# Prologue, first step and drain step rescheduled across the tensor, scalar and vector engines, with the weight staging area re-laid out

A Trainium2 kernel in raw Bass, reviewed for correctness before it was run.

## The reference

~~~python
import numpy as np
import jax
import jax.numpy as jnp
def _softmax(x, axis=-1):
    return jax.nn.softmax(x, axis=axis)
def _gelu(x):
    return jax.nn.gelu(x, approximate=True)
def _silu(x):
    return jax.nn.silu(x)
def _sigmoid(x):
    return jax.nn.sigmoid(x)
def _layernorm(x, axis=-1, eps=1e-5):
    m = jnp.mean(x, axis=axis, keepdims=True)
    v = jnp.var(x, axis=axis, keepdims=True)
    return (x - m) / jnp.sqrt(v + eps)
def _scatter_add(tgt, idx, src, axis=0):
    return tgt.at[idx].add(src)
def _segment_sum(src, seg, n):
    return jax.ops.segment_sum(src, seg, n)
kernel_name = 'mk_conv_seq_d1_conv_nhwc64_566d78'
def setup_inputs(seed: int = 0):
    np.random.seed(seed)
    _w = jnp.asarray
    def _rec_inputs():
        import jax
        import jax.numpy as jnp
        _gk = jax.random.key(seed)
        x = 7.22e-05 + 1 * jax.random.normal(jax.random.fold_in(_gk, 1), (8, 128, 128, 64), jnp.float32)
        return x
    x = _rec_inputs()
    def _L0_conv_setup():
        import jax, jax.numpy as jnp
        import numpy as np
        KR = 3
        def _neighborhood(x):
            B, H, W, C = x.shape
            xp = jnp.pad(x, ((0, 0), (1, 1), (1, 1), (0, 0)))
            views = [xp[:, 1 + i:1 + i + H, 1 + j:1 + j + W, :] for i in (-1, 0, 1) for j in (-1, 0, 1)]
            return jnp.stack(views, axis=3)
        def _conv(x, w, b):
            return jax.lax.conv_general_dilated(x, w, window_strides=(1, 1), padding='SAME', dimension_numbers=('NHWC', 'HWIO', 'NHWC')) + b
        key = jax.random.key(seed)
        ks = jax.random.split(key, 10)
        B, H, W, D = (8, 128, 128, 64)
        g = lambda k, shape, fan: jax.random.normal(k, shape, jnp.float32) * np.float32(1.0 / np.sqrt(fan))
        return {'x': jax.random.normal(ks[0], (B, H, W, D), jnp.float32), 'Q_P': g(ks[1], (D, D), D), 'K_P': g(ks[2], (D, D), D), 'V_P': g(ks[3], (D, D), D), 'ff1_kernel': g(ks[4], (3, 3, D, D), 9 * D), 'ff1_bias': jax.random.normal(ks[5], (D,), jnp.float32) * 0.01, 'ff2_kernel': g(ks[6], (3, 3, D, 2 * D), 9 * D), 'ff2_bias': jax.random.normal(ks[7], (2 * D,), jnp.float32) * 0.01, 'ff3_kernel': g(ks[8], (3, 3, 2 * D, D), 9 * 2 * D), 'ff3_bias': jax.random.normal(ks[9], (D,), jnp.float32) * 0.01}
    _L0_conv_all = _L0_conv_setup()
    _L0_conv_in = {k: v for k, v in _L0_conv_all.items() if k in ('Q_P', 'K_P', 'V_P', 'ff1_kernel', 'ff1_bias', 'ff2_kernel', 'ff2_bias', 'ff3_kernel', 'ff3_bias', )}
    del _L0_conv_all
    return {
        "x": x,
        "L0_conv_Q_P": _L0_conv_in["Q_P"],
        "L0_conv_K_P": _L0_conv_in["K_P"],
        "L0_conv_V_P": _L0_conv_in["V_P"],
        "L0_conv_ff1_kernel": _L0_conv_in["ff1_kernel"],
        "L0_conv_ff1_bias": _L0_conv_in["ff1_bias"],
        "L0_conv_ff2_kernel": _L0_conv_in["ff2_kernel"],
        "L0_conv_ff2_bias": _L0_conv_in["ff2_bias"],
        "L0_conv_ff3_kernel": _L0_conv_in["ff3_kernel"],
        "L0_conv_ff3_bias": _L0_conv_in["ff3_bias"],
    }
def reference(x, L0_conv_Q_P, L0_conv_K_P, L0_conv_V_P, L0_conv_ff1_kernel, L0_conv_ff1_bias, L0_conv_ff2_kernel, L0_conv_ff2_bias, L0_conv_ff3_kernel, L0_conv_ff3_bias):
    import jax
    import jax.numpy as jnp
    def _L0_conv_ref(x, Q_P, K_P, V_P, ff1_kernel, ff1_bias, ff2_kernel, ff2_bias, ff3_kernel, ff3_bias):
        import jax, jax.numpy as jnp
        import numpy as np
        KR = 3
        def _neighborhood(x):
            B, H, W, C = x.shape
            xp = jnp.pad(x, ((0, 0), (1, 1), (1, 1), (0, 0)))
            views = [xp[:, 1 + i:1 + i + H, 1 + j:1 + j + W, :] for i in (-1, 0, 1) for j in (-1, 0, 1)]
            return jnp.stack(views, axis=3)
        def _conv(x, w, b):
            return jax.lax.conv_general_dilated(x, w, window_strides=(1, 1), padding='SAME', dimension_numbers=('NHWC', 'HWIO', 'NHWC')) + b
        B, H, W, D = x.shape
        stk = _neighborhood(x)
        mask = _neighborhood(jnp.ones((B, H, W, 1), x.dtype))
        mask = mask[..., 0]
        q = jnp.einsum('bhwd,de->bhwe', x, Q_P)
        k = jnp.einsum('bhwkd,de->bhwke', stk, K_P)
        v = jnp.einsum('bhwkd,de->bhwke', stk, V_P)
        scores = jnp.einsum('bhwke,bhwe->bhwk', k, q) * mask
        alpha = jax.nn.softmax(scores, axis=-1)
        attn = jnp.einsum('bhwk,bhwke->bhwe', alpha, v)
        t = x + attn
        t_in = t
        t = jax.nn.relu(_conv(t, ff1_kernel, ff1_bias))
        t = jax.nn.relu(_conv(t, ff2_kernel, ff2_bias))
        t = jax.nn.relu(_conv(t, ff3_kernel, ff3_bias))
        return t_in + t
    def _gn(v, G=32, eps=1e-5):
        B_, H_, W_, C_ = v.shape
        g = v.reshape(B_, H_, W_, G, C_ // G)
        m = jnp.mean(g, axis=(1, 2, 4), keepdims=True)
        s = jnp.var(g, axis=(1, 2, 4), keepdims=True)
        return ((g - m) / jnp.sqrt(s + eps)).reshape(v.shape)
    def _ln_c(v, eps=1e-6):
        m = jnp.mean(v, axis=-1, keepdims=True)
        s = jnp.var(v, axis=-1, keepdims=True)
        return (v - m) / jnp.sqrt(s + eps)
    def _ln_t(v, eps=1e-5):
        m = jnp.mean(v, axis=-1, keepdims=True)
        s = jnp.var(v, axis=-1, keepdims=True)
        return (v - m) / jnp.sqrt(s + eps)
    def _to_tokens(v):
        B_, H_, W_, C_ = v.shape
        return v.reshape(B_, H_ * W_, C_)
    def _from_tokens(t, like):
        return t.reshape(like.shape)
    x = _L0_conv_ref(x, L0_conv_Q_P, L0_conv_K_P, L0_conv_V_P, L0_conv_ff1_kernel, L0_conv_ff1_bias, L0_conv_ff2_kernel, L0_conv_ff2_bias, L0_conv_ff3_kernel, L0_conv_ff3_bias)
    return x
_drawn_inputs = setup_inputs
def setup_inputs(seed=0):
    import zlib
    import numpy as np
    out = dict(_drawn_inputs(seed))
    spreads = {}
    factors = {'L0_conv_ff1_bias': 21.716, 'L0_conv_ff2_bias': 8.0, 'L0_conv_ff3_bias': 8.0}
    for name, (base, spread) in spreads.items():
        noise = np.random.default_rng([zlib.crc32(name.encode()), seed]).standard_normal(out[name].shape)
        drawn = base * np.exp(spread * noise) if base else spread * noise
        out[name] = jnp.asarray(drawn.astype(out[name].dtype))
    for name, factor in factors.items():
        out[name] = (out[name] * factor).astype(out[name].dtype)
    return out
~~~

## The kernel before

This version passed the check below.

Parts that the change does not touch are left out, as marked.

~~~python
from contextlib import ExitStack
import concourse.bass as bass
from concourse import mybir
import numpy as np
F32 = mybir.dt.float32
F32R = mybir.dt.float32r
BF16 = mybir.dt.bfloat16
ALU = mybir.AluOpType
ACT = mybir.ActivationFunctionType
AX_X = mybir.AxisListType.X
IMAGES, H, W, C = 8, 128, 128, 64
PAIRS = IMAGES // 2
BAND = 8
BANDS = H // BAND
STEPS = BANDS + 1
ALL_STEPS = PAIRS * STEPS
PATCH = 8
HALO = PATCH + 2
KEYS = HALO * HALO
PATCHES = W // PATCH
GROUP = 4
GROUPS = PATCHES // GROUP
HALF = PATCHES // 2
WP = W + 2
WT = W // 2
RP = BAND // 2
RUN = PAIRS * BANDS
LOADS = RUN + 1
FINAL = RUN + 1
FIRST = 0
DRAIN, LAST = BANDS, BANDS + 1
NEG = -3.0e38
FULL = slice(0, 128)
LOWER, UPPER = slice(0, C), slice(C, 128)
STREAMS = (2, 1, 0, 3)
PARTS = (slice(1, 3), slice(0, 4, 3))
CONV1, CONV3, ODD, EVEN = range(4)
FILLS = 12
ACT_READS, DVE_READS, RELUS = 5, 9, 3
# ... lines 40 to 43 left out
V, MIX, ASK = 1, 2, 3
def pairs1(k):
    return (0, 1) if k == DRAIN else (0, RP)
def pairs2(k):
    return (0, 1) if k == DRAIN else (0, RP)
def pairs3(k):
    return (0, 2) if k == LAST else (0, RP)
def pairs(which, k):
    return (pairs1, pairs3, pairs2, pairs2)[which](k)
def new_slots(which, k):
    return {CONV1: 1, ODD: 1, EVEN: 2}[which] if k == DRAIN else RP
def build(nc, x_bands, x_keys, qt2, kt, vbd, w1, w2, w3, b1, b2, b3, window, eye, eye16, out):
    with ExitStack() as ctx:
        def sb(name, shape, dt):
            return ctx.enter_context(nc.sbuf_tensor(name, shape, dt))
        def pb(name, shape):
            return ctx.enter_context(nc.psum_tensor(name, shape, F32))
        def sem(name):
            return ctx.enter_context(nc.semaphore(name))
# ... lines 63 to 68 left out
        w2l = sb("w2l", [128, 4, 4, 128], F32R)
        w3f = sb("w3f", [128, 4, 4, 128], F32)
        bias = sb("bias", [128, 3], F32)
        window_sb = sb("window_sb", [128, KEYS], BF16)
# ... lines 73 to 79 left out
        xk = sb("xk", [KEYS, PATCHES, 128], F32)
        first_xk = sb("first_xk", [KEYS, PATCHES, 128], F32)
        xr = sb("xr", [128, RP, 2, W], F32)
        rq = sb("rq", [128, PATCHES, C], F32)
        negmax = sb("negmax", [128, GROUPS, GROUP], F32)
        expsum = sb("expsum", [128, GROUPS, GROUP], F32)
        expinv = sb("expinv", [128, GROUPS, GROUP], F32)
        prob = sb("prob", [128, GROUPS, GROUP, KEYS], F32)
        probt = sb("probt", [KEYS, 2, 2, HALF, C], F32)
        y = sb("y", [128, PATCHES, C], F32)
        tf = sb("tf", [128, 2, RP, 2, WP], F32)
        kept = sb("kept", [128, 2, RP, 2, W], F32)
        relued = {w: sb(f"relued{w}", [128, RP, 2, WP], F32) for w in (CONV1, ODD, EVEN)}
        m2_sb = sb("m2_sb", [128, 2, RP, 2, WT], F32)
        size = RP * 2 * W
        work = sb("work", [128, 6 * size], F32)
        sums = [work[:, n * size:(n + 1) * size].rearrange("c (s i w) -> c s i w", s=RP, i=2) for n in range(4)]
        sums1 = work[:, 0:size].rearrange("c (n s i w) -> c n s i w", n=2, s=RP, i=2)
        du = work[:, 4 * size:6 * size].rearrange("c (s m i w) -> c s m i w", s=RP, m=4, i=2)
        dt = sb("dt", [128, RP + 1, 4, 2, WT], F32)
        duh = sb("duh", [128, RP + 1, 4, 2, WT], F32R)
        dul = sb("dul", [128, RP + 1, 4, 2, WT], F32R)
        dodd = sb("dodd", [128, RP + 2, 4, 2, WT], F32)
        deven = sb("deven", [128, RP + 1, 4, 2, WT], F32)
        xc_of, xs_of = [xc], [xs]
        for t, lo in ((deven, 1), (dodd, 2)):
            flat = t[:, lo:lo + RP].rearrange("c s m i w -> c (s m i w)")
            xc_of.append(flat[:, 0:HALO * WP].rearrange("c (r w) -> c r w", w=WP))
            xs_of.append(flat[:, HALO * WP:HALO * WP + BAND * W // 2].rearrange("c (r w) -> c r w", w=W // 2))
        d_new = {CONV1: du, ODD: dodd[:, 2:RP + 2], EVEN: deven[:, 1:RP + 1]}
        at = 0
        raws = []
        for slots in (2, 2, 4, 4):
            n = slots * 3 * 128
            raws.append(work[:, at:at + n].rearrange("c (s t n) -> c s t n", s=slots, t=3))
            at += n
        half1 = work[:, at:at + 512].rearrange("c (i s n) -> c i s n", i=2, s=2)
        half2, half3 = (work[:, at + n:at + n + 512].rearrange("c (s n) -> c s n", s=4) for n in (512, 1024))
        w2_mid = dodd[:].rearrange("c s m i w -> c (s m i w)")[:, 0:1024].rearrange("c (m s n) -> c m s n", m=2, s=4)
        conv_banks = pb("conv_banks", [128, 4, 512])
        side_banks = pb("side_banks", [128, 4, 512])
        near_banks, far_banks = side_banks[:, 0:2], side_banks[:, 2:4]
        r_banks, first_banks = conv_banks[:, 2:4], conv_banks[:, 0:2]
        score_banks = (far_banks, near_banks)
        def conv2_bank(which, j):
            return conv_banks[:, bank_of(which, j)] if j < 2 else side_banks[:, 2 * (which == EVEN) + j % 2]
        mask_in = sem("mask_in")
        const_in = sem("const_in")
        w1_in = sem("w1_in")
        w2_in = sem("w2_in")
        w3_in = sem("w3_in")
        w1_stage = [sem(f"w1{i}_stage") for i in range(2)]
        w2_stage = sem("w2_stage")
        w3_stage = sem("w3_stage")
        w1_ready = sem("w1_ready")
        w2_ready = sem("w2_ready")
        w3_ready = sem("w3_ready")
        zeroed = sem("zeroed")
        pool_zeroed = sem("pool_zeroed")
        qk_done = sem("qk_done")
        qk_ready = sem("qk_ready")
        xc_in = sem("xc_in")
        xk_in = sem("xk_in")
        xr_in = sem("xr_in")
        early_in = [sem(f"early{b}_in") for b in (1, 2)]
        first_xk_in = sem("first_xk_in")
        qk_in = sem("qk_in")
# ... lines 147 to 179 left out
        def schedule(eng, step):
# ... lines 181 to 191 left out
            for n, att in enumerate((ASK, MIX, V, 0)):
                G = RUN - 4 + n
# ... lines 194 to 216 left out
        def combine_weights(engine, wait, raw, mid, half, stage):
# ... lines 218 to 223 left out
            engine.tensor_scalar(mid, mid, 0.5, None, ALU.mult)
            engine.tensor_scalar(g2, g2, -1.0, None, ALU.mult).then_inc(stage, 1)
        def split_weights(engine, wait, raw, wh, wl, mid, stage):
            wait(stage, 3)
# ... lines 228 to 233 left out
            return last
        def whole_weights(engine, wait, raw, wf, half, stage):
            g0, g1, g2 = (raw[:, :, t] for t in range(3))
            engine.tensor_tensor(half, g0, g2, ALU.add).then_inc(stage, 1)
# ... lines 238 to 245 left out
        def _(sp):
# ... lines 247 to 253 left out
            def load_xr(b):
                for i in range(2):
                    for odd, rows in ((i, LOWER), (1 - i, UPPER)):
                        sp.dma_start(xr[rows, :, i],
                                     x_bands[b][i * C:i * C + C, 1 + odd:1 + BAND:2, 1:1 + W]).then_inc(xr_in, 16)
            def keep(to, at, par, lo):
                for i, rows, image in ((0, FULL, FULL), (1, LOWER, UPPER), (1, UPPER, LOWER)):
                    sp.dma_start(kept[rows, to, at:at + 2, i],
                                 tf[image, par, lo:lo + 2, i, 1:1 + W]).then_inc(carried, 16)
            def keep_first(to, par):
                keep(to, 2, par, 0)
            def keep_last(to, par):
                keep(to, 0, par, 2)
            load_xc(0)
            load_xs(0)
            load_xc(1, xc_of[1], early_in[0])
            load_xs(1, xs_of[1], early_in[0])
            sp.dma_start(raws[0], w1).then_inc(w1_in, 16)
            for rows, other in ((LOWER, UPPER), (UPPER, LOWER)):
                sp.dma_start(raws[1][rows], w1[other]).then_inc(w1_in, 16)
            load_xk(0, first_xk, first_xk_in)
            load_xc(2, xc_of[2], early_in[1])
            load_xs(2, xs_of[2], early_in[1])
            load_xr(0)
            sp.dma_start(raws[2], w2).then_inc(w2_in, 16)
            load_xk(1)
            sp.dma_start(raws[3], w3).then_inc(w3_in, 16)
            sp.wait_ge(scores_done, 8)
            load_xs(3)
# ... lines 283 to 289 left out
            def store(G, p, k):
# ... lines 291 to 296 left out
                else:
                    sp.dma_start(slots[:, bass.ds(first, hi - lo)], sums[CONV3][:, lo:hi]).then_inc(sent, 16)
            def step(G, p, k, b, par, att):
                if att >= V:
                    sp.wait_ge(t_ready, b + 1)
# ... lines 302 to 337 left out
        def _(pe):
            def await_r(b):
                pe.wait_ge(xc_in, b * 16 - 16)
                pe.wait_ge(xs_in, b * 32 - 32)
            def r_product(b, xc=xc, xs=xs):
                near, far = xc[:, 1:1 + BAND, 1:65], xs[:]
                for n, band, done, swap in ((0, near, r_done[0], False), (1, far, r_done[1], True)):
# ... lines 345 to 369 left out
            def turn(b, half):
                for a in range(HALF):
                    for n, rows in enumerate((LOWER, UPPER)):
                        last = nc.tensor.transpose(score_banks[half][0:KEYS, n, a * C:(a + 1) * C],
                                                   prob[rows, 2 * half + a // GROUP, a % GROUP], eye_sb[rows, rows])
                        if a == HALF - 1:
                            last.then_inc(turned, 1)
            def mix(b, half, banks=far_banks, xk=xk):
                if half == 0 and b is not FIRST:
                    pe.wait_ge(xk_in, b * 16)
# ... lines 380 to 394 left out
            def tap1(k, i, m, n, rows, o, s, start, stop):
# ... lines 396 to 404 left out
                if stop:
                    mm.then_inc(conv1_done, 1)
            def wholes(k, outer, first, ahead=None):
                for i in range(2):
                    for n, m in enumerate((0, 3) if outer else (2, 1)):
# ... lines 410 to 413 left out
            def quarters(k, outer, first):
                for n, m in enumerate((0, 3) if outer else (2, 1)):
                    for i, rows, o in ((0, LOWER, 0), (0, UPPER, 1), (1, UPPER, 0), (1, LOWER, 1)):
                        if o == 1 or k != DRAIN:
                            tap1(k, i, m, n, rows, o, 1 - o, n == 0 and (first or k == DRAIN), n == 1 and not first)
            def conv3_tile(G, k, j, ahead=None):
                if j == 0:
                    pe.wait_ge(dve_read, middle_read(RUN, EVEN) if G is FINAL else middle_read(G, CONV1, image=0))
# ... lines 422 to 460 left out
            def begin2(G, k, j, b, att):
# ... lines 462 to 475 left out
                for s in range(2):
                    for w in (w2h, w2l):
                        tap2(k, EVEN, j, LOWER, 1 - s, w, duh, s == 0 and w is w2h, False)
                        tap2(k, ODD, j, UPPER, s, w, duh, s == 0 and w is w2h, False)
            def go_on2(G, k, j, ahead=None):
                pe.wait_ge(du_low, G * 2 + (j // 2 + 1))
                for s in range(2):
# ... lines 483 to 487 left out
                odd.then_inc(half_done, 1)
            def end2(G, k, j, ahead=None):
                pe.wait_ge(half_done, G * 8 + (2 * j + 2))
                for n, (w, d) in enumerate(((w2h, duh), (w2l, duh), (w2h, dul))):
# ... lines 492 to 495 left out
                odd.then_inc(tile_done, 1)
                even.then_inc(tile_done, 1)
            pe.wait_ge(qk_in, 32)
            nc.tensor.matmul(near_banks[:, 0, 0:C], qt_sb[:], kt_sb[:], start=True, stop=True).then_inc(qk_done, 1)
            pe.wait_ge(qk_ready, 1)
            pe.wait_ge(xc_in, 16)
            pe.wait_ge(xs_in, 32)
            def masked_scores(b):
                for half in range(2):
                    masks(half)
                    scores(b, half, xc_of[b])
            def turns(b):
                for half in range(2):
                    pe.wait_ge(prob_ready, b * 2 + (half + 1))
                    turn(b, half)
            r_product(0)
            pe.wait_ge(mask_in, 32)
            pe.wait_ge(r_ready, 2)
            masked_scores(0)
            pe.wait_ge(early_in[0], 48)
            r_product(1, xc_of[1], xs_of[1])
            pe.wait_ge(const_in, 16 * 5)
            turns(0)
            pe.wait_ge(first_xk_in, 16)
            mix(FIRST, 0, first_banks, first_xk)
            mix(FIRST, 1, first_banks, first_xk)
            pe.wait_ge(probt_ready, 2)
            pe.wait_ge(r_ready, 4)
            masked_scores(1)
            pe.wait_ge(y_ready, 2)
            v_product(0, first_banks)
            pe.wait_ge(early_in[1], 48)
            r_product(2, xc_of[2], xs_of[2])
            turns(1)
            pe.wait_ge(probt_ready, 4)
            pe.wait_ge(r_ready, 6)
            masked_scores(2)
            pe.wait_ge(t_ready, 1)
            mix(1, 0, first_banks)
            mix(1, 1, first_banks)
            await_r(3)
            r_product(3)
            pe.wait_ge(w1_ready, 1)
            pe.wait_ge(dt_done, 2)
            pe.wait_ge(y_ready, 4)
            def await_next(G, b, att):
                if G is not RUN:
                    pe.wait_ge(dve_read, middle_read(G, EVEN))
                    if att:
                        pe.wait_ge(dt_done, b * 2 + 2)
                    else:
                        pe.wait_ge(t_kept, G * 16 + 32)
                    if att == ASK:
                        await_r(b + 3)
            def await_v(G, b, att):
                if att:
                    pe.wait_ge(dve_read, outer_read(G, EVEN, 1))
# ... lines 553 to 569 left out
            def first_step(b):
                G, k = FIRST, 0
                wholes(k, False, True)
                quarters(k, False, False)
                pe.wait_ge(r_ready, b * 2 + 6)
                wholes(k, True, True)
                quarters(k, True, False)
                pe.wait_ge(w2_ready, 1)
                for _ in range(4):
                    pe.sem_inc(tile_done)
                turns(2)
                pe.wait_ge(probt_ready, 6)
                values_and_scores(b, ASK)
                for j in range(2):
                    begin2(G, k, j, b, ASK)
                    go_on2(G, k, j)
                for j in range(2):
                    end2(G, k, j)
                pe.wait_ge(exp_done, b * GROUPS + (2 * GROUPS + 2))
                mix(b + 1, 0)
                mix(b + 1, 1)
                pe.wait_ge(y_ready, b * 2 + 4)
                turns(b + 2)
                for j in (2, 3):
                    begin2(G, k, j, b, ASK)
                    go_on2(G, k, j)
                pe.wait_ge(w3_ready, 1)
                end2(G, k, 2)
                end2(G, k, 3, lambda: await_next(G, b, ASK))
            def step(G, k, b, att):
                if att == ASK:
                    r_product(b + 2)
                if k == DRAIN:
                    wholes(k, False, True, lambda: await_v(G, b, att))
                    quarters(k, False, False)
                    values_and_scores(b, att)
                    wholes(k, True, True)
                    quarters(k, True, False)
                else:
                    quarters(k, False, True)
                    if att:
                        pe.wait_ge(dve_read, outer_read(G, ODD, 1))
                        pe.wait_ge(y_ready, b * 2 + 2)
                        pe.sem_inc(phase_begun)
                        v_product(b)
                    if att == ASK:
                        pe.wait_ge(dve_read, outer_read(G, EVEN, 1))
                        pe.wait_ge(r_ready, b * 2 + 5)
                        pe.sem_inc(phase_begun)
                        masks(0)
                        scores(b + 2, 0)
                        pe.wait_ge(r_ready, b * 2 + 6)
# ... lines 622 to 633 left out
                if att >= MIX:
                    if att == ASK:
                        pe.wait_ge(exp_done, b * GROUPS + (2 * GROUPS + 2))
                    mix(b + 1, 0)
                    mix(b + 1, 1)
                conv3_tile(G, k, 3, (lambda: await_turn(b, 0)) if att == ASK else None)
                if att == ASK:
                    turn(b + 2, 0)
                begin2(G, k, 0, b, att)
                go_on2(G, k, 0, (lambda: await_turn(b, 1)) if att == ASK else None)
                if att == ASK:
                    turn(b + 2, 1)
                begin2(G, k, 1, b, att)
                go_on2(G, k, 1)
                end2(G, k, 0)
                end2(G, k, 1)
                begin2(G, k, 2, b, att)
                go_on2(G, k, 2)
                begin2(G, k, 3, b, att)
                go_on2(G, k, 3)
                end2(G, k, 2)
                end2(G, k, 3, lambda: await_next(G, b, att))
            def pair(g0, last=False):
                step(g0 + 1, 1, g0 + 2, ASK)
# ... lines 658 to 670 left out
        def _(act):
# ... lines 672 to 686 left out
            def keep_turned(b, half):
                act.wait_ge(turned, b * 4 + (2 * half + 2))
                nc.scalar.copy(probt[:, half],
                               score_banks[half][0:KEYS].rearrange("n i (a q) -> n i a q", q=C)).then_inc(probt_ready, 1)
            def keep_u2(G, k, i):
                lo, hi = pairs1(k)
                act.wait_ge(conv1_done, half1_done(G, k, i))
# ... lines 694 to 708 left out
            def relu_conv1(G, k):
# ... lines 710 to 712 left out
                to = relued[CONV1]
                rows = LOWER if k == DRAIN else FULL
                if k == DRAIN:
                    nc.scalar.copy(to[UPPER, 0, :, 1:1 + W], zeros[UPPER, 0])
                nc.scalar.activation(
                    to[rows, lo:hi, :, 1:1 + W].rearrange("c s i (w n) -> c n s i w", n=2),
                    sums1[rows, :, lo:hi], ACT.Relu, bias=bias[rows, 0:1]).then_inc(relu_done, 1)
            def relu_conv2(G, k, which, behind=0):
# ... lines 721 to 723 left out
                to = relued[which]
                if k == DRAIN and which == EVEN:
                    nc.scalar.copy(to[:, 1, :, 1:1 + W], zeros[:, 0])
                nc.scalar.activation(to[:, lo:hi, :, 1:1 + W], sums[which][:, lo:hi], ACT.Relu,
# ... lines 728 to 730 left out
                if part == 0:
                    act.wait_ge(u_kept, G * 32 + 32)
                streams, n = PARTS[part], new_slots(CONV1, k)
                nc.scalar.copy(duh[:, 1:n + 1, streams], du[:, 0:n, streams]).then_inc(du_high, 1)
            for dst, src in ((qt_sb, qt2), (kt_sb, kt)):
                act.dma_start(dst[:], src).then_inc(qk_in, 16)
            for dst, src in ((window_sb, window), (eye16_sb, eye16)):
                act.dma_start(dst[:], src).then_inc(mask_in, 16)
            for dst, src in ((eye_sb, eye), (v_sb, vbd)):
                act.dma_start(dst[:], src).then_inc(const_in, 16)
            for i, src in enumerate((b1, b2, b3)):
                act.dma_start(bias[:, i:i + 1], src).then_inc(const_in, 16)
            act.wait_ge(zeroed, 1)
            nc.scalar.copy(expinv[:, 0], expsum[:, 0])
            def halves(keep, b, *banks):
                for half in range(2):
                    keep(b, half, *banks)
            def attend(b):
                for g in range(GROUPS):
                    exps(b, g)
            halves(keep_r, 0)
            attend(0)
            halves(keep_r, 1)
            halves(keep_turned, 0)
            halves(keep_y, 0, first_banks)
            attend(1)
            halves(keep_r, 2)
            halves(keep_turned, 1)
            exps(2, 0)
            exps(2, 1)
            halves(keep_y, 1, first_banks)
            halves(keep_r, 3)
            exps(2, 2)
            exps(2, 3)
            act.wait_ge(pool_zeroed, 1)
            act.wait_ge(const_in, 16 * 5)
            def first_step(G, k, b):
                keep_u2(G, k, 0)
                keep_u2(G, k, 1)
                halves(keep_turned, b + 1)
                relu_conv1(G, k)
                act.sem_inc(act_read)
                u_high(G, k, 0)
                attend(b + 2)
                halves(keep_y, b + 1)
                u_high(G, k, 1)
                halves(keep_turned, b + 2)
                keep_m2(G, k, ODD)
                keep_m2(G, k, EVEN)
            def step(G, p, k, b, par, att):
                if p is None:
                    return first_step(G, k, b)
                if att == ASK:
                    keep_r(b + 2, 0)
                    keep_r(b + 2, 1)
                relu_conv2(G, None, ODD, 1)
                relu_conv2(G, None, EVEN, 1)
                keep_u2(G, k, 0)
                keep_u2(G, k, 1)
                if att == ASK:
                    exps(b + 2, 0)
                relu_conv1(G, k)
                if att == ASK:
                    exps(b + 2, 1)
                keep_m2(G, k, CONV3)
                if att == ASK:
                    exps(b + 2, 2)
                u_high(G, k, 0)
                if att == ASK:
                    exps(b + 2, 3)
                if att >= MIX:
                    keep_y(b + 1, 0)
                    keep_y(b + 1, 1)
                u_high(G, k, 1)
                if att == ASK:
                    keep_turned(b + 2, 0)
                    keep_turned(b + 2, 1)
                keep_m2(G, k, ODD)
                keep_m2(G, k, EVEN)
                if k == DRAIN:
                    relu_conv2(G, k, ODD)
                    relu_conv2(G, k, EVEN)
            schedule(act, step)
            keep_m2(FINAL, LAST, CONV3)
        @block.vector
        def _(dve):
            def max_scores(b, half):
                dve.wait_ge(scores_done, b * 8 + (4 * half + 4))
                nc.vector.tensor_reduce(negmax[:, 2 * half:2 * half + 2],
                                        score_banks[half][:, :, 0:GROUP * KEYS].rearrange("q g (a n) -> q g a n", n=KEYS),
                                        AX_X, ALU.max, negate=True).then_inc(max_done, 1)
            def scale(b, half):
                groups = slice(2 * half, 2 * half + 2)
                dve.wait_ge(exp_done, b * GROUPS + (2 * half + 2))
                nc.vector.reciprocal(expinv[:, groups], expsum[:, groups]).then_inc(inv_done, 1)
                dve.wait_ge(inv_done, b * 2 + (half + 1))
                p = prob[:, groups].rearrange("q g a n -> q (g a) n")
                inv = expinv[:, groups].rearrange("q g (a o) -> q (g a) o", o=1).broadcast_to([128, HALF, KEYS])
                nc.vector.tensor_tensor(p, p, inv, ALU.mult).then_inc(prob_ready, 1)
            def add_x(k, b, par, banks=near_banks):
                dve.wait_ge(v_done, b * 4 + 4)
                dve.wait_ge(xr_in, b * 64 + 64)
                if k is not None:
                    dve.wait_ge(carried, carries(k, b))
                for i in (1, 0):
                    o = tf[:, par, :, i, 1:1 + W].rearrange("c r (a s) -> c r a s", s=PATCH)
                    v = banks[:, i].rearrange("c (a r s) -> c r a s", r=RP, s=PATCH)
                    x = xr[:, :, i].rearrange("c r (a s) -> c r a s", s=PATCH)
                    last = nc.vector.tensor_tensor(o, v, x, ALU.add)
                last.then_inc(t_ready, 1)
            def finish(G, k, b):
# ... lines 842 to 844 left out
                o = sums[CONV3][:, lo:hi]
                nc.vector.scalar_tensor_tensor(o, o, 0.0, kept[:, k % 2, lo:hi], ALU.max,
                                               ALU.add).then_inc(out_ready, 1)
            def transform(to, src, slots, part, done):
                if part == 0:
                    x1, x2 = (src[:, 0:slots, :, c:c + W - 1:2] for c in (1, 2))
                    nc.vector.tensor_tensor(to[:, 0:slots, 2], x2, x1, ALU.subtract)
                    nc.vector.tensor_tensor(to[:, 0:slots, 1], x1, x2, ALU.add).then_inc(done, 1)
                else:
                    x0, x2 = (src[:, 0:slots, :, c:c + W].rearrange("c s i (w m) -> c m s i w", m=2) for c in (0, 2))
                    outer = to[:, 0:slots, 0:4:3].rearrange("c s m i w -> c m s i w")
                    nc.vector.tensor_tensor(outer, x0, x2, ALU.subtract).then_inc(done, 1)
            def t_inputs(G, b, par, part):
                if part == 0:
                    dve.wait_ge(t_ready, b + 1)
# ... lines 860 to 863 left out
                transform(dt[:, 1:RP + 1], tf[:, par], RP, part, dt_done)
            def u_low(G, k, part):
                dve.wait_ge(du_high, G * 2 + (part + 1))
                streams, n = PARTS[part], new_slots(CONV1, k)
                nc.vector.tensor_tensor(dul[:, 1:n + 1, streams], du[:, 0:n, streams],
                                        duh[:, 1:n + 1, streams].bitcast(F32), ALU.subtract).then_inc(du_low, 1)
            def middle(G, k, which):
# ... lines 871 to 879 left out
                if which == CONV3:
                    nc.vector.scalar_tensor_tensor(left, m1, bias[:, 2:3], m2, ALU.add, ALU.add)
                    nc.vector.scalar_tensor_tensor(right, m1, bias[:, 2:3], m2, ALU.add,
                                                   ALU.subtract).then_inc(dve_read, 1)
                else:
                    nc.vector.tensor_tensor(left, m1, m2, ALU.add)
                    nc.vector.tensor_tensor(right, m1, m2, ALU.subtract).then_inc(dve_read, 1)
            def middle1(G, k, i):
                lo, hi = pairs1(k)
# ... lines 889 to 891 left out
                dve.wait_ge(conv1_done, half1_done(G, k, i))
                nc.vector.tensor_tensor(sums1[:, 0, lo:hi, i], m1, m2, ALU.add)
                nc.vector.tensor_tensor(sums1[:, 1, lo:hi, i], m1, m2, ALU.subtract).then_inc(dve_read, 1)
            def outer1(G, k):
                dve.wait_ge(conv1_done, G * 8 + 8)
                dve.wait_ge(dve_read, middle_read(G, CONV1))
                if k != DRAIN:
                    m03 = conv_banks[:, 2:4].rearrange("c i (s w) -> c s i w", w=WT)
                    both = sums1.rearrange("c n s i w -> c (n s) i w")
                    nc.vector.tensor_tensor(both, m03, both, ALU.add).then_inc(dve_read, 1)
                else:
                    lo, hi = pairs1(k)
                    for n in range(2):
                        m = conv_banks[:, 2:4, n * 256 + lo * 64:n * 256 + hi * 64]
                        last = nc.vector.tensor_tensor(sums1[:, n, lo:hi], m.rearrange("c i (s w) -> c s i w", w=WT),
                                                       sums1[:, n, lo:hi], ALU.add)
                    last.then_inc(dve_read, 1)
            def outer3(G, k):
# ... lines 910 to 912 left out
                for n in range(2):
                    m = conv_banks[:, bank_of(CONV3, 2 + n)].rearrange("c (s i w) -> c s i w", i=2, w=WT)[:, lo:hi]
                    o = sums[CONV3][:, lo:hi, :, n::2]
                    last = nc.vector.tensor_tensor(o, m, o, ALU.add)
                last.then_inc(dve_read, 1)
            def outer(G, k, which, behind=0):
# ... lines 919 to 922 left out
                dve.wait_ge(dve_read, middle_read(G, which, behind))
                nc.vector.tensor_tensor(both, m03, both, ALU.add).then_inc(dve_read, 1)
            def inputs(G, k, which, part, behind=0):
                if part == 0:
                    dve.wait_ge(relu_done, relus(G, which, behind))
                    if which != CONV1:
                        dve.wait_ge(v_kept, G * 32 + (32 - 32 * behind))
                transform(d_new[which], relued[which], new_slots(which, k), part, d_done[which])
            for c in (0, WP - 1):
                for t in relued.values():
                    nc.vector.memset(t[:, :, :, c:c + 1], 0.0)
                for i in range(2):
                    nc.vector.memset(tf[:, i, :, :, c:c + 1], 0.0)
            nc.vector.memset(expsum[:], 0.0).then_inc(zeroed, 1)
            dve.wait_ge(qk_done, 1)
            nc.vector.tensor_copy(qk[:], near_banks[:, 0, 0:C]).then_inc(qk_ready, 1)
            def maxima(b):
                max_scores(b, 0)
                max_scores(b, 1)
            def scalings(b):
                scale(b, 0)
                scale(b, 1)
            maxima(0)
            dve.wait_ge(w1_in, 48)
            whole_weights(nc.vector, dve.wait_ge, raws[0], w1f[0], half1[:, 0], w1_stage[0])
            scalings(0)
            whole_weights(nc.vector, dve.wait_ge, raws[1], w1f[1], half1[:, 1], w1_stage[1]).then_inc(w1_ready, 1)
            maxima(1)
            dve.wait_ge(pool_zeroed, 1)
            add_x(None, 0, 0, first_banks)
            for part in range(2):
                t_inputs(None, 0, 0, part)
            scalings(1)
            dve.wait_ge(w2_in, 16)
            combine_weights(nc.vector, dve.wait_ge, raws[2], w2_mid, half2, w2_stage)
            maxima(2)
            split_weights(nc.vector, dve.wait_ge, raws[2], w2h, w2l, w2_mid, w2_stage).then_inc(w2_ready, 1)
            scalings(2)
            dve.wait_ge(w3_in, 16)
            whole_weights(nc.vector, dve.wait_ge, raws[3], w3f, half3, w3_stage).then_inc(w3_ready, 1)
            def first_step(G, k, b, par):
                middle1(G, k, 0)
                middle1(G, k, 1)
                outer1(G, k)
                dve.wait_ge(dve_read, outer_read(G, CONV1))
                for _ in range(2):
                    dve.sem_inc(dve_read)
                dve.sem_inc(out_ready)
                inputs(G, k, CONV1, 0)
                add_x(k, b, par)
                u_low(G, k, 0)
                maxima(b + 2)
                inputs(G, k, CONV1, 1)
                t_inputs(G, b, par, 0)
                t_inputs(G, b, par, 1)
                scalings(b + 2)
                u_low(G, k, 1)
                middle(G, k, ODD)
                middle(G, k, EVEN)
            def step(G, p, k, b, par, att):
                if p is None:
                    return first_step(G, k, b, par)
                outer(G, None, ODD, 1)
                outer(G, None, EVEN, 1)
                if att == ASK:
                    add_x(k, b, par)
                    inputs(G, None, ODD, 0, 1)
                    inputs(G, None, ODD, 1, 1)
                    inputs(G, None, EVEN, 0, 1)
                    middle1(G, k, 0)
                    middle1(G, k, 1)
                    max_scores(b + 2, 0)
                else:
                    if k == DRAIN:
                        middle1(G, k, 0)
                        middle1(G, k, 1)
                    inputs(G, None, ODD, 0, 1)
                    inputs(G, None, EVEN, 0, 1)
                    if k != DRAIN:
                        middle1(G, k, 0)
                        middle1(G, k, 1)
                    if att:
                        add_x(k, b, par)
                    inputs(G, None, ODD, 1, 1)
                outer1(G, k)
                if att == ASK:
                    max_scores(b + 2, 1)
                inputs(G, None, EVEN, 1, 1)
                inputs(G, k, CONV1, 0)
                inputs(G, k, CONV1, 1)
                middle(G, k, CONV3)
                if att == ASK:
                    scale(b + 2, 0)
                u_low(G, k, 0)
                if att == ASK:
                    scale(b + 2, 1)
                outer3(G, k)
                u_low(G, k, 1)
                finish(G, k, b)
                if att:
                    t_inputs(G, b, par, 0)
                    t_inputs(G, b, par, 1)
                middle(G, k, ODD)
                middle(G, k, EVEN)
                if k == DRAIN:
                    for which in (ODD, EVEN):
                        outer(G, k, which)
                    for which in (ODD, EVEN):
                        for part in range(2):
                            inputs(G, k, which, part)
            schedule(dve, step)
            middle(FINAL, LAST, CONV3)
# ... lines 1035 to 1051 left out
def kernel(**inputs):
    import concourse.bacc as bacc
    from concourse.bass_utils import run_bass_kernel_spmd
    given = {n.removeprefix("L0_conv_"): np.asarray(a) for n, a in inputs.items()}
    f32 = np.float32
    padded = np.zeros((PAIRS, 2, H + 2, WP, C), f32)
# ... lines 1058 to 1112 left out
    for name, a in data.items():
        arrays[name] = np.ascontiguousarray(a)
        args.append(nc.dram_tensor(name, a.shape, mybir.dt.from_np(a.dtype), kind="ExternalInput").ap())
    out = nc.dram_tensor("out", (128, ALL_STEPS + 1, RP, 2, W), F32, kind="ExternalOutput").ap()
# ... lines 1117 to 1121 left out
~~~

## The change

The change shortens the kernel's start-up. The conv3 weight transform leaves the prologue and runs inside the first step, so its staging moves to part of `work` that the first step does not need until later. Scores and exponentials for band 1 run ahead of band 0's mixing and value product, and vector work in the first step is reordered so that attention and convolution feed each other sooner. In the drain step the conv1 evacuation and middle sums are interleaved with the two conv2 streams.

~~~diff
--- before.py
+++ after.py
@@ -106,16 +106,13 @@
             flat = t[:, lo:lo + RP].rearrange("c s m i w -> c (s m i w)")
             xc_of.append(flat[:, 0:HALO * WP].rearrange("c (r w) -> c r w", w=WP))
             xs_of.append(flat[:, HALO * WP:HALO * WP + BAND * W // 2].rearrange("c (r w) -> c r w", w=W // 2))
         d_new = {CONV1: du, ODD: dodd[:, 2:RP + 2], EVEN: deven[:, 1:RP + 1]}
-        at = 0
         raws = []
-        for slots in (2, 2, 4, 4):
-            n = slots * 3 * 128
-            raws.append(work[:, at:at + n].rearrange("c (s t n) -> c s t n", s=slots, t=3))
-            at += n
-        half1 = work[:, at:at + 512].rearrange("c (i s n) -> c i s n", i=2, s=2)
-        half2, half3 = (work[:, at + n:at + n + 512].rearrange("c (s n) -> c s n", s=4) for n in (512, 1024))
+        for at, n in ((0, 2), (768, 2), (3072, 4), (1536, 4)):
+            raws.append(work[:, at:at + n * 384].rearrange("c (s t n) -> c s t n", s=n, t=3))
+        half1 = work[:, 4608:5120].rearrange("c (i s n) -> c i s n", i=2, s=2)
+        half2, half3 = (work[:, at:at + 512].rearrange("c (s n) -> c s n", s=4) for at in (5120, 1024))
         w2_mid = dodd[:].rearrange("c s m i w -> c (s m i w)")[:, 0:1024].rearrange("c (m s n) -> c m s n", m=2, s=4)
         conv_banks = pb("conv_banks", [128, 4, 512])
         side_banks = pb("side_banks", [128, 4, 512])
         near_banks, far_banks = side_banks[:, 0:2], side_banks[:, 2:4]
@@ -516,17 +513,17 @@
             r_product(1, xc_of[1], xs_of[1])
             pe.wait_ge(const_in, 16 * 5)
             turns(0)
             pe.wait_ge(first_xk_in, 16)
-            mix(FIRST, 0, first_banks, first_xk)
-            mix(FIRST, 1, first_banks, first_xk)
             pe.wait_ge(probt_ready, 2)
             pe.wait_ge(r_ready, 4)
             masked_scores(1)
+            mix(FIRST, 0, first_banks, first_xk)
+            mix(FIRST, 1, first_banks, first_xk)
+            pe.wait_ge(early_in[1], 48)
+            r_product(2, xc_of[2], xs_of[2])
             pe.wait_ge(y_ready, 2)
             v_product(0, first_banks)
-            pe.wait_ge(early_in[1], 48)
-            r_product(2, xc_of[2], xs_of[2])
             turns(1)
             pe.wait_ge(probt_ready, 4)
             pe.wait_ge(r_ready, 6)
             masked_scores(2)
@@ -592,10 +589,10 @@
                 turns(b + 2)
                 for j in (2, 3):
                     begin2(G, k, j, b, ASK)
                     go_on2(G, k, j)
+                end2(G, k, 2)
                 pe.wait_ge(w3_ready, 1)
-                end2(G, k, 2)
                 end2(G, k, 3, lambda: await_next(G, b, ASK))
             def step(G, k, b, att):
                 if att == ASK:
                     r_product(b + 2)
@@ -751,10 +748,10 @@
             halves(keep_r, 0)
             attend(0)
             halves(keep_r, 1)
             halves(keep_turned, 0)
+            attend(1)
             halves(keep_y, 0, first_banks)
-            attend(1)
             halves(keep_r, 2)
             halves(keep_turned, 1)
             exps(2, 0)
             exps(2, 1)
@@ -783,11 +780,15 @@
                 if att == ASK:
                     keep_r(b + 2, 0)
                     keep_r(b + 2, 1)
                 relu_conv2(G, None, ODD, 1)
+                if k == DRAIN:
+                    keep_u2(G, k, 0)
+                    keep_u2(G, k, 1)
                 relu_conv2(G, None, EVEN, 1)
-                keep_u2(G, k, 0)
-                keep_u2(G, k, 1)
+                if k != DRAIN:
+                    keep_u2(G, k, 0)
+                    keep_u2(G, k, 1)
                 if att == ASK:
                     exps(b + 2, 0)
                 relu_conv1(G, k)
                 if att == ASK:
@@ -947,37 +948,38 @@
             whole_weights(nc.vector, dve.wait_ge, raws[0], w1f[0], half1[:, 0], w1_stage[0])
             scalings(0)
             whole_weights(nc.vector, dve.wait_ge, raws[1], w1f[1], half1[:, 1], w1_stage[1]).then_inc(w1_ready, 1)
             maxima(1)
+            scalings(1)
             dve.wait_ge(pool_zeroed, 1)
             add_x(None, 0, 0, first_banks)
             for part in range(2):
                 t_inputs(None, 0, 0, part)
-            scalings(1)
             dve.wait_ge(w2_in, 16)
             combine_weights(nc.vector, dve.wait_ge, raws[2], w2_mid, half2, w2_stage)
             maxima(2)
             split_weights(nc.vector, dve.wait_ge, raws[2], w2h, w2l, w2_mid, w2_stage).then_inc(w2_ready, 1)
             scalings(2)
-            dve.wait_ge(w3_in, 16)
-            whole_weights(nc.vector, dve.wait_ge, raws[3], w3f, half3, w3_stage).then_inc(w3_ready, 1)
             def first_step(G, k, b, par):
                 middle1(G, k, 0)
                 middle1(G, k, 1)
                 outer1(G, k)
                 dve.wait_ge(dve_read, outer_read(G, CONV1))
                 for _ in range(2):
                     dve.sem_inc(dve_read)
                 dve.sem_inc(out_ready)
+                add_x(k, b, par)
                 inputs(G, k, CONV1, 0)
-                add_x(k, b, par)
+                max_scores(b + 2, 0)
                 u_low(G, k, 0)
-                maxima(b + 2)
+                max_scores(b + 2, 1)
                 inputs(G, k, CONV1, 1)
+                scalings(b + 2)
+                u_low(G, k, 1)
+                dve.wait_ge(w3_in, 16)
+                whole_weights(nc.vector, dve.wait_ge, raws[3], w3f, half3, w3_stage).then_inc(w3_ready, 1)
                 t_inputs(G, b, par, 0)
                 t_inputs(G, b, par, 1)
-                scalings(b + 2)
-                u_low(G, k, 1)
                 middle(G, k, ODD)
                 middle(G, k, EVEN)
             def step(G, p, k, b, par, att):
                 if p is None:
@@ -992,12 +994,12 @@
                     middle1(G, k, 0)
                     middle1(G, k, 1)
                     max_scores(b + 2, 0)
                 else:
+                    inputs(G, None, ODD, 0, 1)
                     if k == DRAIN:
                         middle1(G, k, 0)
                         middle1(G, k, 1)
-                    inputs(G, None, ODD, 0, 1)
                     inputs(G, None, EVEN, 0, 1)
                     if k != DRAIN:
                         middle1(G, k, 0)
                         middle1(G, k, 1)
~~~

## The check

The check is the build for the chip, then a run in the instruction-level simulator with its race detector on. The run must end, and the outputs must be finite and agree with the reference within bounds. The ways it can end:

A. it passes
B. a data race: two accesses to the same memory (SBUF, PSUM or DRAM) that nothing orders, a PSUM bank conflict among them
C. a semaphore race: a wait that different increments can meet, or an increment or clear that is not ordered with a wait and can change what the wait sees
D. deadlock or hang: instructions wait on each other for ever, whether the build finds the cycle, the simulator stops, or the run times out
E. NaN or inf turns up in an output or on the way
F. wrong values: finite, but they differ from the reference by more than the check allows
G. a read of memory that was never written or still holds another tile's data, or an access out of bounds
H. the build refuses the kernel: no space, an operand or instruction that the hardware rules do not allow, or a check of the builder such as low-precision accumulation
I. the chip stops the program with an error

## The review, before the run

**Staging layout (highest risk).** `size` is 1024, so `sums1` is columns 0:1024 of `work`. `sums[CONV3]` is 1024:2048, `sums[ODD]` 2048:3072, `sums[EVEN]` 3072:4096 and `du` 4096:6144.

The new staging is:
- `raws[0]` 0:768 and `raws[1]` 768:1536
- `raws[2]` (w2) 3072:4608
- `raws[3]` (w3) 1536:3072
- `half1` 4608:5120, `half2` 5120:5632, `half3` 1024:1536

The conv3 transform now runs after `middle1`, `outer1` and both `inputs(G, k, CONV1, ...)`. By then those have written 0:1024 and 4096:6144. Neither range meets 1024:3072, so the staged w3 is intact. The old place, 3072:4608, would have lost its last 512 columns to `du`, which explains the swap.

`half3` covers part of `raws[1]`, last read before `w1_ready`. PE waits on that before conv1, and DVE has since waited on `conv1_done`. w2 staging meets `du` in slot 0, and `split_weights` has finished with it before `first_step`.

**Least trusted place.** `middle(G, k, ODD)` writes 2048:3072 soon after `whole_weights(nc.vector, ..., raws[3], ...)` reads it. Only Vector program order separates them, with two `t_inputs` between. This is a write after a read on one in-order engine. The Trainium skill (VectorE: DVE Perf Modes) warns about an unsynchronised read after write there, and the hazard here is the opposite one. `sums[CONV3]` is not written until step 1.

**`w3_ready`.** One increment, one wait. PE now waits after `end2(G, k, 2)`, still before the first `conv3_tile` in step 1. `end2` uses only `w2h` and `w2l`. DVE reaches the transform after `u_low(G, k, 1)`, which needs nothing PE does after that wait.

**Prologue cycle check.** PE runs `turns(0)`, `masked_scores(1)`, `mix(FIRST)`, `r_product(2)`, `v_product(0)`, `turns(1)`.
- ACT runs `keep_turned(0)`, `attend(1)`, `keep_y(0)`, `keep_r(2)`, `keep_turned(1)`.
- DVE runs `maxima(1)`, `scalings(1)`, `add_x(0)`.
- `attend(1)` needs scores and maxima for band 1, both issued earlier. `keep_y(0)` needs the mix, which needs no later ACT work. `v_product(0)` waits `y_ready` 2, and `turns(1)` needs `scalings(1)`, which precedes `add_x`. There is no cycle.

**PSUM in the prologue.** `masked_scores(1)` still follows `probt_ready` 2 and `r_ready` 4. `mix` and `v_product(0)` use conv banks 0–1, while `r_product(2)` uses banks 2–3, freed by `r_ready` 4. ACT reading `first_banks` beside `r_product(2)` therefore touches different banks, which the Trainium skill (PSUM — Partial Sum Buffer) allows. `mix(1)` waits `t_ready` 1.

**SBUF reuse in the prologue.** `attend(1)` overwrites `prob` after `keep_turned(0)` has waited for all of `turned` for band 0. `probt` is rewritten only after `turns(1)`, which follows `mix(FIRST)`.

**First step (b = 1).**
- `add_x` needs `v_done` 8. `v_product(1)` depends on `turns(2)` and `probt_ready` 6. ACT copies those before `relu_conv1`, so moving `add_x` ahead of `inputs(G, k, CONV1, 0)` closes no loop.
- `max_scores(3, 0)` needs far-bank scores that PE issues before `begin2`.
- `scalings(3)` needs `attend(3)`, which follows `u_high(G, k, 0)`; its inputs and both maxima are already issued.
- `u_low(G, k, 1)` needs `u_high(G, k, 1)`, which sits behind `keep_y(2)`. That needs `mix(2)`, after `end2` of tiles 0 and 1, which need only `du_low` 1.
- `dve_read` keeps its order and its seven increments: three conv1 reads, two `sem_inc`, two middles.

**Drain step.** ACT moves `keep_u2` before the EVEN relu. `relu_done` stays ODD, EVEN, CONV1 and the `act_read` order is unchanged. The ODD relu already waits for an outer read that follows the previous `middle(..., EVEN)`, so no earlier middle sum is still pending. DVE's `inputs(ODD, 0)` waits `v_kept` at G·32, as every ordinary step does before `middle1`.

**Shapes and numerics.** `n * 384` gives 768 and 1536, matching the rearranges. No arithmetic changes.

Remaining doubt lies in the omitted wait bodies and in how strictly the detector treats same-engine reuse.

A 0.86, B 0.05, C 0.01, D 0.04, E 0.005, F 0.02, G 0.005, H 0.005, I 0.005

Forecast: A

## The result

The version failed with a data race.

~~~text
RaceCondition: Single-core race (core 0)
WRITE(work) without proper synchronization with prior op READ(work) which is DVE instruction #82, but this WRITE is only synchronized with DVE instructions through #81.
Prior Instruction I-7029 : DVE TensorCopy wait:S[w3_stage]>=2 out=[dt.float32@w3f_set:[[2048, 128], [1, 512]]] in=[dt.float32@work_set+1536:[[6144, 128], [384, 4], [1, 128]]] 
Current Instruction I-7039 : DVE TensorTensor wait:S[tile_done]>=7 out=[dt.float32@work_set+2048:[[6144, 128], [2, 512]]] in=[dt.float32@conv_banks_set+1024:[[2048, 128], [1, 512]], dt.float32@m2_sb_set:[[1024, 128], [1, 512]]] op=AluOpType.add 
~~~

## The repair

A later version passed the same check. Against the failing version:

~~~diff
--- before.py
+++ after.py
@@ -973,18 +973,19 @@
                 u_low(G, k, 0)
                 max_scores(b + 2, 1)
                 inputs(G, k, CONV1, 1)
                 scalings(b + 2)
                 u_low(G, k, 1)
                 dve.wait_ge(w3_in, 16)
                 whole_weights(nc.vector, dve.wait_ge, raws[3], w3f, half3, w3_stage).then_inc(w3_ready, 1)
                 t_inputs(G, b, par, 0)
                 t_inputs(G, b, par, 1)
+                dve.wait_ge(w3_ready, 1)
                 middle(G, k, ODD)
                 middle(G, k, EVEN)
             def step(G, p, k, b, par, att):
                 if p is None:
                     return first_step(G, k, b, par)
                 outer(G, None, ODD, 1)
                 outer(G, None, EVEN, 1)
                 if att == ASK:
                     add_x(k, b, par)
~~~

## Why

**The fault.** The change moves `whole_weights(nc.vector, dve.wait_ge, raws[3], w3f, half3, w3_stage).then_inc(w3_ready, 1)` from the prologue into `first_step`. It also moves `raws[3]` to columns 1536:3072 of `work`. `sums[ODD]` is columns 2048:3072 of the same tensor, and `middle(G, k, ODD)` writes it shortly after the transform. No semaphore wait on the Vector queue between the last reads of `raws[3]` and that write proves those reads complete.

**The two instructions in the message.**
- The prior read is a Vector copy into `w3f` from `work_set+1536` with pattern `[384, 4], [1, 128]`. This is `g0`, the first tap of the four slots of `raws[3]`. It reads columns 1536–1663, 1920–2047, 2304–2431 and 2688–2815.
- The current write goes to `work_set+2048` with pattern `[2, 512]`, the even columns from 2048 to 3070. Its inputs are bank 2 of `conv_banks` and `m2_sb`. It is the `left` result of `middle(G, k, ODD)`: `nc.vector.tensor_tensor(left, m1, m2, ALU.add)`.
- The last two slots of the read, 2304–2431 and 2688–2815, lie inside the written range, so 128 columns per partition are shared.

**Why nothing orders them.** The write waits for `S[tile_done]>=7`. In PE's `first_step` four `pe.sem_inc(tile_done)` give 4, `end2(G, k, 0)` gives 6, and the odd half of `end2(G, k, 1)` gives 7. All of this precedes PE's `pe.wait_ge(w3_ready, 1)`, so `tile_done` carries no news of the transform.

On the Vector queue, `t_inputs` waits for `t_ready`. Its increment comes from `add_x`, which is issued before the transform. The checker knows Vector instructions only "through #81", and the read is #82. That #82 itself waits for `w3_stage` 2 suggests #81 is the instruction that raises it, but that part of `whole_weights` is not printed.

**Why the version before passed.** There the w3 transform ran before `first_step`. Inside `first_step`, `outer1` increments `dve_read` and `dve.wait_ge(dve_read, outer_read(G, CONV1))` waits for it. An increment by a later Vector instruction, waited for on the Vector queue, covered every staging read of the prologue against the writes after that wait. The move placed the transform behind that wait, and no later one replaced it.

**The repair.** Its only line is `dve.wait_ge(w3_ready, 1)` before `middle(G, k, ODD)`. The instruction returned by `whole_weights` increments `w3_ready`, so the Vector queue now waits until the transform has completed before it overwrites the staging. That supplies the missing order rather than hiding the access, and the version with it passed. PE also waits for `w3_ready` at 1 and nothing lowers it in the printed code, so the second waiter takes nothing away.

**What had no part in it.** The repair leaves the rest of the change as it was and passes. That clears the reordered prologue on PE, ACT and DVE, the new place of PE's `w3_ready` wait, the interleaved drain step, the moved `add_x`, and the staging of `w1` and `w2`. The new address of `raws[3]` is half of the cause but was kept. Moving the transform with the old address 3072:4608 would have met `du` at 4096, already written by `inputs(G, k, CONV1, ...)` (not run).

**Not settled.** The failing run stopped at this race, so no output values of that version are known. Whether any later reads in the transform would have been reported too is also not shown.

## On a chip

Harm on a chip is unlikely, though no chip run is shown: the read and the write are on one in-order Vector queue, with the three tensor operations of `t_inputs` between them. The Trainium skill (VectorE: DVE Perf Modes) measures, between instructions of one engine, stale data only for a read directly after a write, removed by one intervening operation, and no write after a read. That the checker alone objects is an inference from this page and the code order.

## The review in hindsight

The review found the exact place, named it least trusted, and then let it go. The step that went wrong is "This is a write after a read on one in-order engine", followed by "the hazard here is the opposite one." It judged the pair by what the skill page reports of the hardware, and assumed without checking that the check's race detector also accepts program order within one engine. Its closing doubt, "how strictly the detector treats same-engine reuse", was the real question, yet it gave B only 0.05.

The code held a way to find the gap. In the version before, which passed, the reuse of the staged w2 and w3 weights by the Vector engine was covered by a wait on the Vector queue for its own later increment: `dve.wait_ge(dve_read, outer_read(G, CONV1))` after `outer1`. Asking which wait covers each staging read against each later write to `work` shows that the moved transform falls behind that one. `t_ready` comes from the earlier `add_x`, and `tile_done` 7 comes from PE work ahead of its `w3_ready` wait. The list of covers comes out empty for the last reads of `raws[3]` against `sums[ODD]`.

The address work was right: 2048:3072 against 1536:3072 is the overlap the tool reports. The checks of the prologue order, PSUM banks and drain step were borne out by the repaired version passing with those lines unchanged.

## What to carry to other kernels

When work on a shared scratch buffer moves later in one engine's stream, list for each later overwrite the wait that proves the earlier read complete, same-engine pairs included. A wait that covered the old position may now stand before the moved code and cover nothing. Under this race detector, program order on one engine did not order a write after a read. Separate whether the chip would survive the pair from whether the check accepts it.
